# Attention recurrence: the value-minus-error step moves from the Pool engine to the Vector engine, with a double-buffered `pred` and adjusted waits

A Trainium2 kernel in raw Bass, reviewed for correctness before it was run.

## The reference

~~~python
import numpy as np
import jax
import jax.numpy as jnp
def _softmax(x, axis=-1):
    return jax.nn.softmax(x, axis=axis)
def _gelu(x):
    return jax.nn.gelu(x, approximate=True)
def _silu(x):
    return jax.nn.silu(x)
def _sigmoid(x):
    return jax.nn.sigmoid(x)
def _layernorm(x, axis=-1, eps=1e-05):
    m = jnp.mean(x, axis=axis, keepdims=True)
    v = jnp.var(x, axis=axis, keepdims=True)
    return (x - m) / jnp.sqrt(v + eps)
def _scatter_add(tgt, idx, src, axis=0):
    return tgt.at[idx].add(src)
def _segment_sum(src, seg, n):
    return jax.ops.segment_sum(src, seg, n)
kernel_name = 'mk_sandwich_d1_jaxref_r2_46a774'
def setup_inputs(seed: int=0):
    np.random.seed(seed)
    _w = jnp.asarray
    def _L0_attn_setup():
        import jax, jax.numpy as jnp
        import numpy as np
        from jax import lax
        B, T, D, H = (4, 2048, 512, 16)
        d = D // H
        key = jax.random.key(seed)
        k0, k1, k2, k3, k4 = jax.random.split(key, 5)
        s = 1.0 / np.sqrt(D)
        x = jax.random.normal(k0, (B, T, D), dtype=jnp.float32)
        Wv = jax.random.normal(k1, (D, D), dtype=jnp.float32) * s
        Wo = jax.random.normal(k2, (D, D), dtype=jnp.float32) * s
        Wg = jax.random.normal(k3, (H, D), dtype=jnp.float32) * s
        Wb = jax.random.normal(k4, (H, D), dtype=jnp.float32) * s
        return {'x': x, 'Wv': Wv, 'Wo': Wo, 'Wg': Wg, 'Wb': Wb}
    _L0_attn_in = _L0_attn_setup()
    def _L0_ffn_setup():
        import jax, jax.numpy as jnp
        import numpy as np
        LN_EPS = 0.001
        EPS = 1e-05
        QB = 128.0
        def ste_round(x):
            return x + jax.lax.stop_gradient(jnp.round(x) - x)
        key = jax.random.key(seed)
        k1, k2 = jax.random.split(key)
        x = jax.random.normal(k1, (4, 4096, 512), dtype=jnp.float32)
        weight = jax.random.normal(k2, (512, 512), dtype=jnp.float32) * 0.02
        ln_gamma = jnp.ones((512,), dtype=jnp.float32)
        ln_beta = jnp.zeros((512,), dtype=jnp.float32)
        return {'x': x, 'weight': weight, 'ln_gamma': ln_gamma, 'ln_beta': ln_beta}
    _L0_ffn_in = _L0_ffn_setup()
    _d = {'L0_attn_x': _L0_attn_in['x'], 'L0_attn_Wv': _L0_attn_in['Wv'], 'L0_attn_Wo': _L0_attn_in['Wo'], 'L0_attn_Wg': _L0_attn_in['Wg'], 'L0_attn_Wb': _L0_attn_in['Wb'], 'L0_ffn_weight': _L0_ffn_in['weight'], 'L0_ffn_ln_gamma': _L0_ffn_in['ln_gamma'], 'L0_ffn_ln_beta': _L0_ffn_in['ln_beta']}
    _x0 = _d['L0_attn_x']
    _d['L0_attn_x'] = jax.random.normal(jax.random.fold_in(jax.random.key(seed), 1), (4, 4096, 512), dtype=_x0.dtype)
    del _x0
    return _d
def reference(L0_attn_x, L0_attn_Wv, L0_attn_Wo, L0_attn_Wg, L0_attn_Wb, L0_ffn_weight, L0_ffn_ln_gamma, L0_ffn_ln_beta):
    def _L0_attn_ref(x, Wv, Wo, Wg, Wb):
        import jax, jax.numpy as jnp
        import numpy as np
        from jax import lax
        B, T, D, H = (4, 2048, 512, 16)
        d = D // H
        Bb, Tt, Dd = x.shape
        dd = Dd // H
        rk = x.reshape(Bb, Tt, H, dd)
        rk = rk / jnp.maximum(jnp.linalg.norm(rk, axis=-1, keepdims=True), 1e-12)
        wk = jnp.pad(rk[:, :-1], ((0, 0), (1, 0), (0, 0), (0, 0)))
        v = (x @ Wv.T).reshape(Bb, Tt, H, dd)
        gate = jax.nn.sigmoid(x @ Wg.T)
        beta = jax.nn.sigmoid(x @ Wb.T)
        def step(S, inp):
            rk_t, wk_t, v_t, g_t, b_t = inp
            pred = jnp.einsum('bhk,bhkd->bhd', wk_t, S)
            err = (v_t - pred) * b_t[..., None]
            S = S + wk_t[..., None] * err[..., None, :]
            o = jnp.einsum('bhk,bhkd->bhd', rk_t, S) * g_t[..., None]
            return (S, o)
        to_time = lambda a: jnp.moveaxis(a, 1, 0)
        xs = (to_time(rk), to_time(wk), to_time(v), to_time(gate), to_time(beta))
        S0 = jnp.zeros((Bb, H, dd, dd), x.dtype)
        _, out = lax.scan(step, S0, xs)
        out = jnp.moveaxis(out, 0, 1).reshape(Bb, Tt, Dd)
        return out @ Wo.T
    def _L0_ffn_ref(x, weight, ln_gamma, ln_beta):
        import jax, jax.numpy as jnp
        import numpy as np
        LN_EPS = 0.001
        EPS = 1e-05
        QB = 128.0
        def ste_round(x):
            return x + jax.lax.stop_gradient(jnp.round(x) - x)
        mu = jnp.mean(x, axis=-1, keepdims=True)
        var = jnp.var(x, axis=-1, keepdims=True)
        xn = (x - mu) * jax.lax.rsqrt(var + LN_EPS) * ln_gamma + ln_beta
        beta = jnp.mean(jnp.abs(weight))
        w_q = jnp.clip(ste_round(weight / (beta + EPS)), -1.0, 1.0)
        gamma = jnp.max(jnp.abs(xn))
        xq = jnp.clip(xn * QB / gamma, -QB + EPS, QB - EPS)
        y = jnp.einsum('bsd,du->bsu', xq, w_q)
        return y * (gamma * beta / QB)
    x = L0_attn_x
    x = x + _layernorm(_L0_attn_ref(_layernorm(x, axis=-1), L0_attn_Wv, L0_attn_Wo, L0_attn_Wg, L0_attn_Wb), axis=-1)
    x = x + _layernorm(_L0_ffn_ref(_layernorm(x, axis=-1), L0_ffn_weight, L0_ffn_ln_gamma, L0_ffn_ln_beta), axis=-1)
    return x
_drawn_inputs = setup_inputs
def setup_inputs(seed=0):
    import zlib
    import numpy as np
    out = dict(_drawn_inputs(seed))
    spreads = {'L0_ffn_ln_gamma': (1.0, 0.2), 'L0_ffn_ln_beta': (0.0, 0.1)}
    factors = {}
    for name, (base, spread) in spreads.items():
        noise = np.random.default_rng([zlib.crc32(name.encode()), seed]).standard_normal(out[name].shape)
        drawn = base * np.exp(spread * noise) if base else spread * noise
        out[name] = jnp.asarray(drawn.astype(out[name].dtype))
    for name, factor in factors.items():
        out[name] = (out[name] * factor).astype(out[name].dtype)
    return out
~~~

## The kernel before

This version passed the check below.

Parts that the change does not touch are left out, as marked.

~~~python
from contextlib import ExitStack
import concourse.bass as bass
from concourse import mybir
ALU = mybir.AluOpType
ACT = mybir.ActivationFunctionType
AX_X = mybir.AxisListType.X
F32 = mybir.dt.float32
F16 = mybir.dt.float16
I32 = mybir.dt.int32
RMAX = bass.bass_isa.ReduceOp.max
RADD = bass.bass_isa.ReduceOp.add
P = 128
B, T, D, H = 4, 4096, 512, 16
HD = D // H
C = P // B
KB = D // P
NT = T // C
BODY = 8
HALF = C // 2
LN_EPS = 1e-5
FFN_LN_EPS = 1e-3
QB, Q_EPS = 128.0, 1e-5
NORM2_MIN = 1e-24
LN_SHIFT = 40
G = 4
NG = NT // G
PARTS3 = ((0, 0), (0, 1), (1, 0))
def setup(nc, io, k):
    with ExitStack() as ctx:
        def sb(name, shape, dt=F32):
            return ctx.enter_context(nc.sbuf_tensor(name, shape, dt))
        def sem(name):
            return ctx.enter_context(nc.semaphore(name))
# ... lines 34 to 50 left out
        banks = [ctx.enter_context(nc.psum_tensor(f"sbank{i}", [P, D], F32)) for i in range(2)]
# ... lines 52 to 131 left out
        def _(dve):
# ... lines 133 to 165 left out
            dve.wait_ge(cmp_s, 2)
            dve.tensor_tensor(k["wq"][:, :, :], above[:, :, :], below[:, :, :], ALU.subtract).then_inc(wq_s, 1)
            dve.wait_ge(scaled, len(turns) + 1)
            dve.tensor_reduce(wo_sum[:, :], wt["o"][:, :, :], AX_X, ALU.add).then_inc(wo_summed, 1)
# ... lines 170 to 179 left out
            for n, (parts, full) in enumerate(pairs):
                dve.wait_ge(hi_s, n + 1)
                dve.tensor_tensor(parts[:, 1, :, :], full[:, :, :], parts[:, 0, :, :], ALU.subtract).then_inc(lo_s, 1)
            dve.wait_ge(lo_s, 3)
            dve.wait_ge(wq_s, 1)
LAG_LOAD = 12
LAG_STATS = 11
LAG_VAR = 10
LAG_XHAT = 9
LAG_TURN = 9
LAG_NORM = 8
LAG_V = 7
LAG_GRAM = 6
LAG_OUT = -1
LAG_Y = -2
LAG_RES = -3
LAG_STATS2 = -4
LAG_Z = -5
LAG_MAX = -6
FIRST, LAST = -LAG_LOAD, NT - 1 - LAG_MAX
def attention(nc, io, k):
    with ExitStack() as ctx:
        def sb(name, shape, dt=F32):
            return ctx.enter_context(nc.sbuf_tensor(name, shape, dt))
        def bank(name):
            return ctx.enter_context(nc.psum_tensor(name, [P, D], F32))
        def sem(name):
            return ctx.enter_context(nc.semaphore(name))
        x_in = sb("x_in", [P, 4, D])
        x_res = sb("x_res", [P, 4, D])
        ln_sum = sb("ln_sum", [P, 2])
        ln_mean = sb("ln_mean", [P, 4, 2])
        ln_var = sb("ln_var", [P, 2])
        ln_sc = sb("ln_sc", [P, 2, 4])
        unread = {(n, m): sb(f"unread_{n}_{m}", [P, D]) for n, m in (("ln", "sum"), ("ln", "var"), ("y", "var"), ("z", "var"))}
        x_hat = sb("x_hat", [P, 4, D])
        x_sq = sb("x_sq", [P, 2, D])
        xt = sb("xt", [P, 4, 2, KB, P], F16)
        ss = sb("ss", [P, 2, H])
        ss_raw = sb("ss_raw", [P, H])
        ss_ln = sb("ss_ln", [P, H])
        rn0 = sb("rn0", [P, 2, H])
        rn_t = sb("rn_t", [P, 2, H])
        rn = sb("rn", [P, 2, H])
        val = sb("val", [P, 8, D])
        g_exp = sb("g_exp", [P, 2, 2 * H])
        g_den = sb("g_den", [P, 2 * H])
        gates = sb("gates", [P, 8, 2 * H])
        gate = sb("gate", [P, 8, H])
        key = sb("key", [P, 2, D])
        key_t = sb("key_t", [P, 8, H, C])
        key_b = sb("key_b", [P, 8, D])
        b_mask = sb("b_mask", [P, 2, H, C])
        m_t = sb("m_t", [P, 2, H, C])
        sys = sb("sys", [P, 2, C, C])
        t_t = sb("t_t", [P, 2, 2, H, C])
        rhs = sb("rhs", [P, 2, D])
        err = sb("err", [P, 2, D])
        state = sb("state", [P, 2, D])
        pred = sb("pred", [P, D])
        o_g = sb("o_g", [P, 2, D])
        ot = sb("ot", [P, 2, 2, KB, P], F16)
        y_var = sb("y_var", [P, 2])
        y_sc = sb("y_sc", [P, 2, 4])
        x1 = sb("x1", [P, 4, D])
        z_sum = sb("z_sum", [P, 2])
        z_mean = sb("z_mean", [P, 4, 2])
        z_var = sb("z_var", [P, 2])
        z_sc = sb("z_sc", [P, 2, 5])
        z = sb("z", [P, 2, D])
        ps_elim, ps_ot, ps_v, ps_g = bank("ps_elim"), bank("ps_ot"), bank("ps_v"), bank("ps_g")
        ps_gram, ps_chain, ps_s, ps_y = bank("ps_gram"), bank("ps_chain"), bank("ps_s"), bank("ps_y")
        ps_xt = ps_gram
        most = (HALF - 1) * HALF
        prod = ps_elim[:, 0:2 * most].rearrange("p (r n) -> p r n", r=2)
        x_loaded = [sem(f"x_loaded{i}") for i in range(4)]
        res_loaded = [sem(f"res_loaded{i}") for i in range(4)]
        x1_stored = [sem(f"x1_stored{i}") for i in range(4)]
        gate_done = [sem(f"gate_done{i}") for i in range(8)]
        elim_prod = [sem(f"elim_prod{i}") for i in range(2)]
        elim_done = [sem(f"elim_done{i}") for i in range(2)]
        names = """first_gate ln_sums ln_mean ln_var ln_veps ln_rstd ln_scale xhat_done sq_done xt_psum xt_hi xt_lo
            ss_sum ss_done ln_done rn0_done rn_sq rn_half rn_done v_psum g_psum v_done gexp_done gden_done gates_done gate_moved
            key_done keyt_done keyb_done bmask_done gram_psum mt_done
            sys_done diag_done tt_done
            pred_psum rhs_done err_psum err_done s_psum state_done
            pred_done o_done ot_psum ot_hi ot_lo y_psum
            y_var y_veps y_rstd x1_done
            z_mean z_var z_gain z_veps z_rstd z_scale z_done z_kept
            max_done min_done""".split()
        s = {n: sem(n) for n in names}
        def spread(a):
            return a.unsqueeze(2).to_broadcast([P, H, HD])
        def heads(a):
            return a.rearrange("p (h e) -> p h e", h=H)
        def on(base, step, lag):
            n = times(base, BODY, step + lag)
            return n, (step + lag) % BODY, not isinstance(n, int) or 0 <= n < NT
        def upto(count):
            return min(count, NT) if isinstance(count, int) else count
        def times(base, many, more):
            return more if base is None else base * many + more
        def wait(eng, semaphore, count):
            if not isinstance(count, int) or count > 0:
                eng.wait_ge(semaphore, count)
        def quads(base, step, lag):
            return times(base, BODY // 4, (step + lag) // 4)
        def eights(base, step, lag):
            return times(base, BODY // 8, (step + lag) // 8)
        def run(eng, step):
            turns = (NT - LAG_LOAD) // BODY
            for j in range(FIRST, BODY):
                step(None, j)
            with eng.Fori(1, turns) as base:
# ... lines 294 to 308 left out
        def _(sp):
            def step(base, j):
# ... lines 311 to 317 left out
                if live:
                    wait(sp, s["gates_done"], n + 1)
                    sp.dma_start(gate[1:P, l, :], gates[0:P - 1, l, H:2 * H]).then_inc(s["gate_moved"], 16)
                    wait(sp, s["gate_moved"], n * 16 + 16)
                    if isinstance(n, int) and n == 0:
                        sp.wait_ge(s["first_gate"], 1)
                    sp.dma_start(gate[0:P:C, l, :], gates[C - 1:P:C, (l - 1) % 8, H:2 * H]).then_inc(gate_done[l], 16)
                n, l, live = on(base, j, 0)
                if live:
# ... lines 327 to 337 left out
        def _(pool):
            pool.memset(state[:, 0, :], 0.0).then_inc(s["state_done"], 1)
            pool.memset(gates[:, BODY - 1, :], 0.0).then_inc(s["first_gate"], 1)
            def step(base, j):
# ... lines 342 to 350 left out
                    pool.tensor_tensor(sc[:, 1:2], ln_mean[:, l % 4, 0:1], sc[:, 0:1], ALU.mult).then_inc(s["ln_scale"], 1)
                n, l, live = on(base, j, LAG_STATS2)
                if live:
                    wait(pool, s["x1_done"], n + 1)
                    wait(pool, s["z_var"], n - 3)
                    pool.tensor_tensor(z_mean[:, l % 4, :], z_sum[:, l % 2:l % 2 + 1].to_broadcast([P, 2]), k["mean_scales"][:, :],
                                       ALU.mult).then_inc(s["z_mean"], 1)
                n, l, live = on(base, j, LAG_STATS)
                if live:
                    wait(pool, s["ln_sums"], n + 1)
                    wait(pool, s["ln_var"], n - 3)
                    pool.tensor_tensor(ln_mean[:, l % 4, :], ln_sum[:, l % 2:l % 2 + 1].to_broadcast([P, 2]), k["mean_scales"][:, :],
                                       ALU.mult).then_inc(s["ln_mean"], 1)
                n, l, live = on(base, j, LAG_GRAM)
                if live:
                    wait(pool, s["gates_done"], n + 1)
                    wait(pool, s["mt_done"], n - 1)
                    wait(pool, s["s_psum"], n - 7)
                    beta = gates[:, l, 0:H]
                    pool.tensor_tensor(b_mask[:, l % 2, :, :], spread(beta),
                                       k["neg_mask"][:, :].unsqueeze(1).to_broadcast([P, H, C]), ALU.mult).then_inc(s["bmask_done"], 1)
                    pool.tensor_tensor(heads(key_b[:, l, :]), heads(key[:, l % 2, :]), spread(beta),
                                       ALU.mult).then_inc(s["keyb_done"], 1)
                n, l, live = on(base, j, LAG_RES)
                if live:
                    wait(pool, s["y_var"], n + 1)
                    wait(pool, s["x1_done"], n - 1)
                    sc = y_sc[:, l % 2, :]
                    pool.tensor_tensor(sc[:, 2:3], y_var[:, l % 2:l % 2 + 1], k["attn_eps"][:, :], ALU.add).then_inc(s["y_veps"], 1)
                    wait(pool, s["y_veps"], n + 1)
                    pool.tensor_tensor(sc[:, 0:1], sc[:, 2:3], k["neg_half"][:, :], ALU.pow).then_inc(s["y_rstd"], 1)
                n, l, live = on(base, j, LAG_V)
                if live:
                    wait(pool, s["rn_done"], n + 1)
                    wait(pool, s["keyt_done"], n - 1)
                    wait(pool, s["keyb_done"], n - 1)
                    pool.tensor_tensor(heads(key[:, l % 2, :]), heads(x_hat[:, l % 4, :]), spread(rn[:, l % 2, :]),
                                       ALU.mult).then_inc(s["key_done"], 1)
                n, l, live = on(base, j, LAG_Z)
                if live:
                    wait(pool, s["z_var"], n + 1)
                    wait(pool, s["z_done"], n - 1)
                    sc = z_sc[:, l % 2, :]
                    pool.tensor_tensor(sc[:, 2:3], z_var[:, l % 2:l % 2 + 1], k["z_gain"][:, :], ALU.mult).then_inc(s["z_gain"], 1)
                    wait(pool, s["z_gain"], n + 1)
                    pool.tensor_tensor(sc[:, 3:4], sc[:, 2:3], k["z_eps"][:, :], ALU.add).then_inc(s["z_veps"], 1)
                    wait(pool, s["z_veps"], n + 1)
                    pool.tensor_tensor(sc[:, 0:1], sc[:, 3:4], k["neg_half"][:, :], ALU.pow).then_inc(s["z_rstd"], 1)
                    wait(pool, s["z_rstd"], n + 1)
                    pool.tensor_tensor(sc[:, 1:2], z_mean[:, l % 4, 0:1], sc[:, 0:1], ALU.mult).then_inc(s["z_scale"], 1)
                    wait(pool, s["z_scale"], n + 1)
                    pool.tensor_copy(k["z_scale"][:, bass.ds(n * 2, 2)], sc[:, 0:2]).then_inc(s["z_kept"], 1)
                n, l, live = on(base, j, 0)
                if live:
                    wait(pool, s["err_done"], n + 1)
                    wait(pool, s["o_done"], n)
                    pool.tensor_tensor(pred[:, :], val[:, l, :], err[:, l % 2, :], ALU.subtract).then_inc(s["pred_done"], 1)
                    wait(pool, s["pred_done"], n + 1)
                    wait(pool, s["ot_psum"], n - 1)
                    wait(pool, gate_done[l], eights(base, j, 0) * 16 + 16)
                    pool.tensor_tensor(heads(o_g[:, l % 2, :]), heads(pred[:, :]), spread(gate[:, l, :]),
                                       ALU.mult).then_inc(s["o_done"], 1)
            run(pool, step)
        @block.scalar
        def _(act):
            def step(base, j):
                n, l, live = on(base, j, LAG_STATS)
                if live:
                    act.wait_ge(x_loaded[l % 4], quads(base, j, LAG_STATS) * 16 + 16)
                    wait(act, s["ln_sums"], n)
                    wait(act, s["ln_mean"], n - 1)
                    nc.scalar.activation(unread["ln", "sum"][:, :], x_in[:, l % 4, :], ACT.Copy,
                                         accum_out=ln_sum[:, l % 2:l % 2 + 1]).then_inc(s["ln_sums"], 1)
                n, l, live = on(base, j, LAG_RES)
                if live:
                    wait(act, s["y_psum"], n + 1)
                    wait(act, s["y_var"], n)
                    wait(act, s["y_veps"], n - 1)
                    nc.scalar.activation(unread["y", "var"][:, :], ps_y[:, :], ACT.Square, scale=D ** -0.5,
                                         accum_out=y_var[:, l % 2:l % 2 + 1]).then_inc(s["y_var"], 1)
                n, l, live = on(base, j, LAG_STATS2)
                if live:
                    wait(act, s["z_var"], n)
                    wait(act, s["z_mean"], n + 1)
                    wait(act, s["z_gain"], n - 1)
                    nc.scalar.activation(unread["z", "var"][:, :], x1[:, l % 4, :], ACT.Square, scale=D ** -0.5, bias=z_mean[:, l % 4, 1:2],
                                         accum_out=z_var[:, l % 2:l % 2 + 1]).then_inc(s["z_var"], 1)
                n, l, live = on(base, j, LAG_VAR)
                if live:
                    wait(act, s["ln_var"], n)
                    wait(act, s["ln_mean"], n + 1)
                    wait(act, s["ln_veps"], n - 1)
                    nc.scalar.activation(unread["ln", "var"][:, :], x_in[:, l % 4, :], ACT.Square, scale=D ** -0.5, bias=ln_mean[:, l % 4, 1:2],
                                         accum_out=ln_var[:, l % 2:l % 2 + 1]).then_inc(s["ln_var"], 1)
                n, l, live = on(base, j, LAG_XHAT)
                if live:
                    wait(act, s["ln_scale"], n + 1)
                    act.wait_ge(x_loaded[l % 4], quads(base, j, LAG_XHAT) * 16 + 16)
                    wait(act, s["xt_psum"], n - 3)
                    wait(act, s["key_done"], n - 3)
                    sc = ln_sc[:, l % 2, :]
                    nc.scalar.activation(x_hat[:, l % 4, :], x_in[:, l % 4, :], ACT.Identity,
                                         scale=sc[:, 0:1], bias=sc[:, 1:2]).then_inc(s["xhat_done"], 1)
                    wait(act, s["ss_sum"], n - 1)
                    nc.scalar.activation(x_sq[:, l % 2, :], x_in[:, l % 4, :], ACT.Square,
                                         scale=sc[:, 0:1], bias=sc[:, 1:2]).then_inc(s["sq_done"], 1)
                n, l, live = on(base, j, LAG_NORM)
                if live:
                    wait(act, s["ss_done"], n + 1)
                    wait(act, s["rn0_done"], n)
                    nc.scalar.activation(ss_ln[:, :], ss[:, l % 2, :], ACT.Ln, scale=float(2 ** LN_SHIFT)).then_inc(s["ln_done"], 1)
                    wait(act, s["ln_done"], n + 1)
                    wait(act, s["rn_done"], n - 1)
                    nc.scalar.activation(rn0[:, l % 2, :], ss_ln[:, :], ACT.Exp, scale=-0.5,
                                         bias=k["rn_bias"][:, 0:1]).then_inc(s["rn0_done"], 1)
                n, l, live = on(base, j, LAG_Z)
                if live:
                    wait(act, s["z_scale"], n + 1)
                    wait(act, s["max_done"], n)
                    wait(act, s["min_done"], n)
                    wait(act, s["x1_done"], n + 1)
                    sc = z_sc[:, l % 2, :]
                    nc.scalar.activation(z[:, l % 2, :], x1[:, l % 4, :], ACT.Identity,
                                         scale=sc[:, 0:1], bias=sc[:, 1:2]).then_inc(s["z_done"], 1)
                n, l, live = on(base, j, LAG_V)
                if live:
                    wait(act, s["v_psum"], n + 1)
                    wait(act, s["o_done"], n - 7)
                    wait(act, s["rhs_done"], n - 7)
                    nc.scalar.activation(val[:, l, :], ps_v[:, :], ACT.Copy).then_inc(s["v_done"], 1)
                n, l, live = on(base, j, 0)
                if live:
                    wait(act, s["err_psum"], n + 1)
                    wait(act, s["o_done"], n - 1)
                    wait(act, s["s_psum"], n - 1)
                    nc.scalar.activation(err[:, l % 2, :], ps_chain[:, :], ACT.Copy).then_inc(s["err_done"], 1)
                n, l, live = on(base, j, LAG_OUT)
                if live:
                    wait(act, s["ot_psum"], n + 1)
                    wait(act, s["y_psum"], n - 1)
                    nc.scalar.activation(ot[:, l % 2, 0, :, :].rearrange("p k t -> p (k t)"), ps_ot[:, :],
                                         ACT.Copy).then_inc(s["ot_hi"], 1)
                n, l, live = on(base, j, LAG_TURN)
                if live:
                    wait(act, s["xt_psum"], n + 1)
                    wait(act, s["g_psum"], n - 3)
                    last, most, src = later(l, 0)
                    nc.scalar.activation(last, src[:, :, :, 0:1], ACT.Copy)
                    nc.scalar.activation(most, src[:, :, :, 1:C], ACT.Copy).then_inc(s["xt_hi"], 1)
                n, l, live = on(base, j, LAG_V)
                if live:
                    wait(act, s["g_psum"], n + 1)
                    wait(act, s["gden_done"], n - 1)
                    nc.scalar.activation(g_exp[:, l % 2, :], ps_g[:, 0:2 * H], ACT.Exp,
                                         scale=k["gate_unit"][:, 0:1]).then_inc(s["gexp_done"], 1)
                n, l, live = on(base, j, 0)
                if live:
                    wait(act, s["s_psum"], n + 1)
                    wait(act, s["pred_psum"], n)
                    nc.scalar.activation(state[:, (l + 1) % 2, :], ps_s[:, :], ACT.Copy).then_inc(s["state_done"], 1)
            nc.scalar.preload_act_table_set("natural_log_exp_and_others")
            run(act, step)
        @block.vector
        def _(dve):
            def pair(base, j, ahead):
                q = j // 2 + ahead
                return times(base, BODY // 2, q), base is not None or 0 <= q < NT // 2, q % 2, times(base, BODY // 4, q // 2)
            def systems(base, j):
                q, live, r, _ = pair(base, j, 2)
                if live and j % 2 == 0:
                    wait(dve, s["mt_done"], q * 2 + 2)
                    wait(dve, s["tt_done"], q - 1)
                    dve.transpose(sys[:, r, :, :], m_t[:, :, :, :].rearrange("p a h i -> p i (a h)")).then_inc(s["sys_done"], 1)
            def diagonal(base, j):
                q, live, r, _ = pair(base, j, 2)
                if live and j % 2 == 0:
                    dve.wait_ge(s["sys_done"], q + 1)
                    flat = sys[:, r, :, :].rearrange("p i k -> p (i k)")
                    dve.memset(flat[:, 0:C * C:C + 1], 1.0).then_inc(s["diag_done"], 1)
            def solve(base, j, part):
                lo, hi = (1, 8) if j % 2 == 0 else (8, HALF)
                mine = range(lo + (hi - lo) * part // 3, lo + (hi - lo) * (part + 1) // 3)
                for c in mine:
                    old, young = (pair(base, j, 1), c + HALF - 1), (pair(base, j, 2), c)
                    for (q, live, r, before), c in (old, young):
                        if not live:
                            continue
                        shape = [P, C - 1 - c, c]
# ... lines 539 to 552 left out
            def solved(base, j):
                q, live, r, before = pair(base, j, 1)
                if live and j % 2 == 1:
                    dve.wait_ge(elim_done[r], before * (C - 2) + (C - 2))
                    wait(dve, s["err_psum"], q * 2 - 2)
                    dve.transpose(t_t[:, r, :, :, :].rearrange("p a h i -> p i (a h)"), sys[:, r, :, :]).then_inc(s["tt_done"], 1)
            dve.memset(k["z_ends"][:, 0, :], -3.0e38).then_inc(s["max_done"], 1)
            dve.memset(k["z_ends"][:, 1, :], 3.0e38).then_inc(s["min_done"], 1)
            def step(base, j):
                n, l, live = on(base, j, 0)
                if live:
                    wait(dve, s["pred_psum"], n + 1)
                    wait(dve, s["v_done"], n + 1)
                    wait(dve, s["err_psum"], n - 1)
                    dve.tensor_tensor(rhs[:, l % 2, :], val[:, l, :], ps_chain[:, :], ALU.subtract).then_inc(s["rhs_done"], 1)
                systems(base, j)
                diagonal(base, j)
# ... lines 570 to 574 left out
                    wait(dve, s["rn_half"], n)
                    dve.tensor_tensor(t[:, 0, :], y, y, ALU.mult).then_inc(s["rn_sq"], 1)
                m, k_l, k_live = on(base, j, LAG_TURN)
                if k_live:
                    wait(dve, s["sq_done"], m + 1)
                    wait(dve, s["ss_done"], m)
                    dve.tensor_reduce(ss_raw[:, :], heads(x_sq[:, k_l % 2, :]), AX_X, ALU.add).then_inc(s["ss_sum"], 1)
                if live:
                    wait(dve, s["rn_sq"], n + 1)
                    wait(dve, s["rn_done"], n)
                    dve.scalar_tensor_tensor(out=t[:, 1, :], in0=t[:, 0, :], scalar=-0.5, in1=ss[:, l % 2, :],
                                             op0=ALU.mult, op1=ALU.mult).then_inc(s["rn_half"], 1)
                if k_live:
                    wait(dve, s["ss_sum"], m + 1)
                    wait(dve, s["ln_done"], m - 1)
                    wait(dve, s["rn_half"], m - 1)
                    dve.tensor_scalar(ss[:, k_l % 2, :], ss_raw[:, :], NORM2_MIN, None, ALU.max).then_inc(s["ss_done"], 1)
                if live:
                    wait(dve, s["rn_half"], n + 1)
                    wait(dve, s["key_done"], n - 1)
                    dve.scalar_tensor_tensor(out=rn[:, l % 2, :], in0=t[:, 1, :], scalar=1.5, in1=y,
                                             op0=ALU.add, op1=ALU.mult).then_inc(s["rn_done"], 1)
                m, m_l, m_live = on(base, j, LAG_GRAM)
                if m_live:
                    wait(dve, s["gram_psum"], m + 1)
                    wait(dve, s["bmask_done"], m + 1)
                    wait(dve, s["sys_done"], times(base, BODY // 2, (j + LAG_GRAM) // 2))
                    flat = m_t[:, m_l % 2, :, :].rearrange("p h i -> p (h i)")
                    dve.tensor_tensor(flat, ps_gram[:, :], b_mask[:, m_l % 2, :, :].rearrange("p h i -> p (h i)"),
                                      ALU.mult).then_inc(s["mt_done"], 1)
                n, l, live = on(base, j, LAG_RES)
                if live:
                    wait(dve, s["z_done"], n - 3)
                    if not isinstance(n, int) or n >= 4:
                        dve.wait_ge(x1_stored[l % 4], quads(base, j, LAG_RES) * 16)
                    dve.wait_ge(res_loaded[l % 4], quads(base, j, LAG_RES) * 16 + 16)
                    wait(dve, s["y_rstd"], n + 1)
                    wait(dve, s["z_mean"], n - 1)
                    dve.scalar_tensor_tensor(out=x1[:, l % 4, :], in0=ps_y[:, :], scalar=y_sc[:, l % 2, 0:1], in1=x_res[:, l % 4, :],
                                             op0=ALU.mult, op1=ALU.add, accum_out=z_sum[:, l % 2:l % 2 + 1]).then_inc(s["x1_done"], 1)
                solve(base, j, 1)
                n, l, live = on(base, j, LAG_MAX)
                if live:
                    wait(dve, s["z_done"], n + 1)
                    dve.wait_ge(s["max_done"], n + 1)
                    dve.tensor_tensor(k["z_ends"][:, 0, :], z[:, l % 2, :], k["z_ends"][:, 0, :], ALU.max).then_inc(s["max_done"], 1)
                    dve.wait_ge(s["min_done"], n + 1)
                    dve.tensor_tensor(k["z_ends"][:, 1, :], z[:, l % 2, :], k["z_ends"][:, 1, :], ALU.min).then_inc(s["min_done"], 1)
                o, o_l, o_live = on(base, j, LAG_OUT)
                if o_live:
                    wait(dve, s["ot_hi"], o + 1)
                    wait(dve, s["y_psum"], o - 1)
                    dve.tensor_tensor(ot[:, o_l % 2, 1, :, :].rearrange("p k t -> p (k t)"), ps_ot[:, :],
                                      ot[:, o_l % 2, 0, :, :].rearrange("p k t -> p (k t)"), ALU.subtract).then_inc(s["ot_lo"], 1)
                n, l, live = on(base, j, LAG_TURN)
                if live:
                    wait(dve, s["xt_hi"], n + 1)
                    wait(dve, s["g_psum"], n - 3)
                    (last_hi, most_hi, src), (last, most, _) = later(l, 0), later(l, 1)
                    dve.tensor_tensor(last, src[:, :, :, 0:1], last_hi, ALU.subtract)
                    dve.tensor_tensor(most, src[:, :, :, 1:C], most_hi, ALU.subtract).then_inc(s["xt_lo"], 1)
                n, l, live = on(base, j, LAG_V)
                if live:
                    wait(dve, s["key_done"], n + 1)
                    wait(dve, s["pred_psum"], n - 7)
                    wait(dve, s["gram_psum"], n - 7)
                    dve.transpose(key_t[:, l, :, :], heads(key[:, l % 2, :])).then_inc(s["keyt_done"], 1)
                n, l, live = on(base, j, LAG_V)
                if live:
                    wait(dve, s["gexp_done"], n + 1)
                    wait(dve, s["gates_done"], n)
                    dve.tensor_scalar(g_den[:, :], g_exp[:, l % 2, :], 1.0, None, ALU.add).then_inc(s["gden_done"], 1)
                if live:
                    wait(dve, s["gden_done"], n + 1)
                    wait(dve, gate_done[(l + 1) % 8], eights(base, j, LAG_V + 1) * 16)
                    wait(dve, s["keyb_done"], n - 7)
                    wait(dve, s["o_done"], n - 7)
                    dve.reciprocal(gates[:, l, :], g_den[:, :]).then_inc(s["gates_done"], 1)
                solve(base, j, 2)
                solved(base, j)
            run(dve, step)
        @block.tensor
        def _(pe):
            def blocks():
                for h in range(H):
                    for b in range(B):
                        yield h, slice(C * b, C * b + C), slice(HD * h, HD * h + HD)
            def chain_ready(base, j):
                n, l, live = on(base, j, 0)
                if live:
                    wait(pe, s["state_done"], n + 1)
                    wait(pe, s["keyt_done"], n + 1)
            def error_ready(base, j):
                n, l, live = on(base, j, 0)
                if live:
                    wait(pe, s["tt_done"], times(base, BODY // 2, j // 2 + 1))
                    wait(pe, s["rhs_done"], n + 1)
            def gram_ready(base, j):
                n, l, live = on(base, j, LAG_GRAM)
                if live:
                    wait(pe, s["xt_lo"], upto(times(base, BODY, j + LAG_TURN)))
                    wait(pe, s["keyt_done"], n + 1)
            def update_ready(base, j):
                n, l, live = on(base, j, 0)
                if live:
                    wait(pe, s["keyb_done"], n + 1)
                    wait(pe, s["err_done"], n + 1)
            def project(out, lhs, weights, steps):
                for i in steps:
                    kb, (a, w) = i // 3, PARTS3[i % 3]
                    last = pe.matmul(out, lhs[:, a, kb, :], weights[:, w, kb, :], start=(i == 0), stop=(i == 3 * KB - 1))
                return last
            WHOLE = 3 * KB
            PART = WHOLE // 2
            def step(base, j):
                n, l, live = on(base, j, 0)
                if live:
                    if not on(base, j - 1, LAG_Y)[2]:
                        chain_ready(base, j)
                    for h, q, e in blocks():
                        last = pe.matmul(ps_chain[q, e], key_t[q, l, h, :], state[q, l % 2, e], start=True, stop=True)
                    last.then_inc(s["pred_psum"], 1)
                v, v_l, v_live = on(base, j, LAG_V)
                if v_live:
                    wait(pe, s["v_done"], v)
                    wait(pe, s["xt_lo"], upto(v + 2))
                    project(ps_v[:, :], xt[:, v_l % 4], k["wv"], range(PART - 1))
                gram_ready(base, j)
                if v_live:
                    project(ps_v[:, :], xt[:, v_l % 4], k["wv"], range(PART - 1, PART))
                n, l, live = on(base, j, LAG_GRAM)
                if live:
                    for h, q, e in blocks():
                        last = pe.matmul(ps_gram[q, e], key_t[q, l, h, :], key_t[q, l, h, :], start=True, stop=True)
                    last.then_inc(s["gram_psum"], 1)
                if v_live:
                    project(ps_v[:, :], xt[:, v_l % 4], k["wv"], range(PART, WHOLE - 1))
                error_ready(base, j)
                if v_live:
                    project(ps_v[:, :], xt[:, v_l % 4], k["wv"], range(WHOLE - 1, WHOLE)).then_inc(s["v_psum"], 1)
                n, l, live = on(base, j, 0)
                if live:
                    for h, q, e in blocks():
                        last = pe.matmul(ps_chain[q, e], t_t[q, l // 2 % 2, l % 2, h, :], rhs[q, l % 2, e], start=True, stop=True)
                    last.then_inc(s["err_psum"], 1)
                n, l, live = on(base, j, LAG_OUT)
                if live:
                    wait(pe, s["ot_lo"], n)
                    wait(pe, s["o_done"], n + 1)
                    for kb in range(KB):
                        last = pe.transpose(ps_ot[:, P * kb:P * kb + P], o_g[:, l % 2, P * kb:P * kb + P], k["ident"][:, :])
                    last.then_inc(s["ot_psum"], 1)
                n, l, live = on(base, j, LAG_TURN)
# ... lines 728 to 747 left out
                if live:
                    for h, q, e in blocks():
                        last = pe.matmul(ps_s[q, e], key_b[q, l, e], err[q, l % 2, e],
                                         start=(isinstance(n, int) and n == 0 and h == 0), stop=True, skip_group_check=True)
                    last.then_inc(s["s_psum"], 1)
# ... lines 753 to 757 left out
FLAG_LOAD = 5
FLAG_Z = 3
FLAG_T = 2
FLAG_CLIP = 1
FBODY = 8
def feed_forward(nc, io, k):
    with ExitStack() as ctx:
        def sb(name, shape, dt=F32):
            return ctx.enter_context(nc.sbuf_tensor(name, shape, dt))
        def sem(name):
            return ctx.enter_context(nc.semaphore(name))
# ... lines 769 to 792 left out
        ps_z = [ctx.enter_context(nc.psum_tensor(f"ps_z{i}", [P, G * P], F32)) for i in range(KB)]
        ps_f = [ctx.enter_context(nc.psum_tensor(f"ps_f{i}", [P, D], F32)) for i in range(G)]
# ... lines 795 to 892 left out
        def _(dve):
# ... lines 894 to 939 left out
            def step(base, j):
# ... lines 941 to 962 left out
                if live:
                    dve.wait_ge(s["f_hi"], g + 1)
                    wait(dve, s["f_y"], (g - 1) * G)
                    dve.tensor_tensor(xq[:, r % 2, 1, :, :], uc[:, :, :], xq[:, r % 2, 0, :, :], ALU.subtract).then_inc(s["f_lo"], 1)
                sums(base, j, 0, 2)
            run(dve, step)
# ... lines 969 to 993 left out
def build(nc, x, Wv, Wo, Wg, Wb, Wf, gamma, beta, out):
    io = dict(x=x, Wv=Wv, Wo=Wo, Wg=Wg, Wb=Wb, Wf=Wf, gamma=gamma, beta=beta, out=out)
    with ExitStack() as ctx:
        def sb(name, shape, dt=F32):
            return ctx.enter_context(nc.sbuf_tensor(name, shape, dt))
        k = dict(
# ... lines 1000 to 1008 left out
            x1_dram=nc.dram_tensor("x1_scratch", (NT, P, D), F32).ap(),
# ... lines 1010 to 1013 left out
_INS = ["L0_attn_x", "L0_attn_Wv", "L0_attn_Wo", "L0_attn_Wg", "L0_attn_Wb", "L0_ffn_weight", "L0_ffn_ln_gamma", "L0_ffn_ln_beta"]
def kernel(**inputs):
# ... lines 1016 to 1021 left out
    for name in _INS:
        a = _np.ascontiguousarray(inputs[name])
        arrays[f"in_{name}"] = a
        args.append(nc.dram_tensor(f"in_{name}", a.shape, _mybir.dt.from_np(a.dtype), kind="ExternalInput").ap())
    out = nc.dram_tensor("out_0", (B, T, D), F32, kind="ExternalOutput").ap()
# ... lines 1027 to 1030 left out
~~~

## The change

The change takes the subtraction that forms `pred` off the Pool engine's path. The Vector engine now computes `val - ps_chain` straight from PSUM, so it need not wait for the Scalar engine's `err` copy in SBUF. `pred` gets two slots so that the Vector engine can run ahead of Pool's gating multiply. The tensor engine waits on `pred_done` before it overwrites `ps_chain`, and the Scalar engine drops a wait that protected a Pool read which no longer exists.

~~~diff
--- before.py
+++ after.py
@@ -235,9 +235,9 @@
         t_t = sb("t_t", [P, 2, 2, H, C])
         rhs = sb("rhs", [P, 2, D])
         err = sb("err", [P, 2, D])
         state = sb("state", [P, 2, D])
-        pred = sb("pred", [P, D])
+        pred = sb("pred", [P, 2, D])
         o_g = sb("o_g", [P, 2, D])
         ot = sb("ot", [P, 2, 2, KB, P], F16)
         y_var = sb("y_var", [P, 2])
         y_sc = sb("y_sc", [P, 2, 4])
@@ -401,15 +401,12 @@
                     wait(pool, s["z_scale"], n + 1)
                     pool.tensor_copy(k["z_scale"][:, bass.ds(n * 2, 2)], sc[:, 0:2]).then_inc(s["z_kept"], 1)
                 n, l, live = on(base, j, 0)
                 if live:
-                    wait(pool, s["err_done"], n + 1)
-                    wait(pool, s["o_done"], n)
-                    pool.tensor_tensor(pred[:, :], val[:, l, :], err[:, l % 2, :], ALU.subtract).then_inc(s["pred_done"], 1)
                     wait(pool, s["pred_done"], n + 1)
                     wait(pool, s["ot_psum"], n - 1)
                     wait(pool, gate_done[l], eights(base, j, 0) * 16 + 16)
-                    pool.tensor_tensor(heads(o_g[:, l % 2, :]), heads(pred[:, :]), spread(gate[:, l, :]),
+                    pool.tensor_tensor(heads(o_g[:, l % 2, :]), heads(pred[:, l % 2, :]), spread(gate[:, l, :]),
                                        ALU.mult).then_inc(s["o_done"], 1)
             run(pool, step)
         @block.scalar
         def _(act):
@@ -480,9 +477,8 @@
                     nc.scalar.activation(val[:, l, :], ps_v[:, :], ACT.Copy).then_inc(s["v_done"], 1)
                 n, l, live = on(base, j, 0)
                 if live:
                     wait(act, s["err_psum"], n + 1)
-                    wait(act, s["o_done"], n - 1)
                     wait(act, s["s_psum"], n - 1)
                     nc.scalar.activation(err[:, l % 2, :], ps_chain[:, :], ACT.Copy).then_inc(s["err_done"], 1)
                 n, l, live = on(base, j, LAG_OUT)
                 if live:
@@ -625,8 +621,13 @@
                     wait(dve, s["ot_hi"], o + 1)
                     wait(dve, s["y_psum"], o - 1)
                     dve.tensor_tensor(ot[:, o_l % 2, 1, :, :].rearrange("p k t -> p (k t)"), ps_ot[:, :],
                                       ot[:, o_l % 2, 0, :, :].rearrange("p k t -> p (k t)"), ALU.subtract).then_inc(s["ot_lo"], 1)
+                n, l, live = on(base, j, 0)
+                if live:
+                    wait(dve, s["err_psum"], n + 1)
+                    wait(dve, s["o_done"], n - 1)
+                    dve.tensor_tensor(pred[:, l % 2, :], val[:, l, :], ps_chain[:, :], ALU.subtract).then_inc(s["pred_done"], 1)
                 n, l, live = on(base, j, LAG_TURN)
                 if live:
                     wait(dve, s["xt_hi"], n + 1)
                     wait(dve, s["g_psum"], n - 3)
@@ -661,8 +662,9 @@
                         yield h, slice(C * b, C * b + C), slice(HD * h, HD * h + HD)
             def chain_ready(base, j):
                 n, l, live = on(base, j, 0)
                 if live:
+                    wait(pe, s["pred_done"], n)
                     wait(pe, s["state_done"], n + 1)
                     wait(pe, s["keyt_done"], n + 1)
             def error_ready(base, j):
                 n, l, live = on(base, j, 0)
~~~

## The check

The check is the build for the chip, then a run in the instruction-level simulator with its race detector on. The run must end, and the outputs must be finite and agree with the reference within bounds. The ways it can end:

A. it passes
B. a data race: two accesses to the same memory (SBUF, PSUM or DRAM) that nothing orders, a PSUM bank conflict among them
C. a semaphore race: a wait that different increments can meet, or an increment or clear that is not ordered with a wait and can change what the wait sees
D. deadlock or hang: instructions wait on each other for ever, whether the build finds the cycle, the simulator stops, or the run times out
E. NaN or inf turns up in an output or on the way
F. wrong values: finite, but they differ from the reference by more than the check allows
G. a read of memory that was never written or still holds another tile's data, or an access out of bounds
H. the build refuses the kernel: no space, an operand or instruction that the hardware rules do not allow, or a check of the builder such as low-precision accumulation
I. the chip stops the program with an error

## The review, before the run

**`ps_chain`, two readers (highest risk).** After the error matmuls, ACT runs `activation(err[:, l % 2, :], ps_chain[:, :], ACT.Copy)` behind `wait(act, s["err_psum"], n + 1)`. DVE now runs `tensor_tensor(pred[:, l % 2, :], val[:, l, :], ps_chain[:, :], ...)` behind the same `err_psum` count, not behind `err_done`. Both read all 128 partitions of one bank. The Trainium skill's PSUM page says that two engines on one bank and quadrant collide even when both only read, ACT with DVE included. The pair therefore needs an order.

For n >= 1 there is one, by accident of placement. Just before `pred`, DVE waits `ot_hi` at `o + 1` = n. ACT issues `ot_hi` for tile n-1 after the `err` copy of tile n in the same step. The kernel already relies on in-order completion within an engine, as with `last` and `most` under one `xt_hi`.

For n = 0, `o` = -1, so `o_live` is false and that wait is not emitted.
- The other ACT events DVE has waited for by then are `v_done`, the `sq_done` of tile 9 and, through the tile-8 norm work, `ln_done`/`rn0_done`. ACT issues all of them before `err` 0.
- `LAG_MAX` and `LAG_RES` are not live at step 0. `xt_hi` and `gexp_done` for this step come after `pred`.
- In the other direction, ACT's `err` 0 waits only for `err_psum` >= 1; its `s_psum` count is negative and skipped.

So `err` 0 and `pred` 0 are released by the same increment, with no edge either way. Real overlap is likely too. After the gram matmuls, DVE has the mask multiply and a third of a solve left. PE still has about half a projection plus 64 small error matmuls, so both readers are probably already waiting. No other ACT/DVE pair in the shown attention code is like this: `ps_ot`, `ps_xt` and `ps_y` are read by ACT first, and DVE follows through a data dependency.

**`ps_chain`, writers.** The next chain matmuls wait `pred_done` >= n, meaning tiles up to n-1 were read by DVE. `state_done` >= n+1 covers ACT, whose state copy follows its `err` copy. Error matmuls wait for `rhs_done`. Safe.

**`pred` slots.** Tile n reuses the slot of tile n-2, and `wait(dve, s["o_done"], n - 1)` covers Pool's read of it. Pool reads after `pred_done` >= n+1. Safe.

**`err` slots.** The only reader left is the state matmul, and `s_psum` >= n-1 covers tile n-2. Dropping `o_done` is sound.

**`val` slots.** Tile n+7 overwrites the slot of tile n-1. `o_done` >= n implies that `pred` n-1 finished, and `rhs_done` is also waited. DVE already waited `v_done` in `rhs`.

**`o_g` and `gate`.** `ot_psum` n-1 and `gate_done[l]` are unchanged.

**Deadlock.** DVE's `pred` n needs `err_psum` n+1. PE reaches that with `xt_lo` and `keyt_done` from DVE's previous step and `rhs` n from earlier in this step. Chain n+1 needs `pred` n, which depends on nothing PE does later. At n = 0 the wait count is 0 and is skipped. No cycle was found.

**Semaphores.** `pred_done` has a single producer, one increment per tile, and is monotonic over 32 tiles. Its producer moves from Pool to DVE entirely.

**Space and operand rules.** `pred` grows by 2 KiB per partition; the attention buffers come to about 156 KiB before constants, which should fit. The new instruction has one PSUM input and one SBUF input, the same form as `rhs`.

**Numerics.** The fp32 value is the same as before, read from PSUM instead of its fp32 copy. Nothing unwritten is read.

The least trustworthy place is `wait(dve, s["err_psum"], n + 1)` before the new subtraction, at tile 0. Waiting on `err_done` would order the two reads. The remaining doubt is whether the detector counts two reads of one bank.

A 0.31, B 0.60, C 0.01, D 0.03, E 0.01, F 0.01, G 0.01, H 0.01, I 0.01

Forecast: B

## The result

The version failed with a data race.

~~~text
PsumBankConflict: PSUM bank conflict (core 0): DVE READ(ps_chain) and the earlier Activation READ(ps_chain) both use PSUM bank 5, partitions 0-31, and nothing orders them: the earlier instruction is Activation instruction #105 and engine DVE is only synchronized with Activation instructions through #103. Two engines may not access one 2048-byte PSUM bank within the same 32-partition quadrant at the same time, reads included and whether or not their bytes overlap (here partitions 0-127 on Activation and 0-127 on DVE): the bank is one single-ported RAM per partition and the hardware does not arbitrate. On trn2 the NEFF runs to completion and NRT reports TRAINIUM_NC_ERROR_TYPE_PSUM_COLLISION (NRT_EXEC_COMPLETED_WITH_ERR, code 1004), a colliding read can return corrupted data and a colliding Activation or DVE write is mostly dropped; measured for every pairing of a PE write, an Activation read or write and a DVE read or write in one block, clean across quadrants and across banks. Order the two with a semaphore wait, or put them on different banks. (neuron-cc's scheduler fences such pairs, in a pass concourse does not run; Tile serializes the accesses to each PSUM bank.)
Prior Instruction I-2519 : ACT Activation wait:S[err_psum]>=1 out=[dt.float32@err_set:[[1024, 128], [1, 512]]] in=[dt.float32@ps_chain_set:[[512, 128], [1, 512]], 0, 1, 0] func=ActivationFunctionType.Copy  update:S[err_done]++1
Current Instruction I-4486 : DVE TensorTensor wait:S[err_psum]>=1 out=[dt.float32@pred_set:[[1024, 128], [1, 512]]] in=[dt.float32@val_set:[[4096, 128], [1, 512]], dt.float32@ps_chain_set:[[512, 128], [1, 512]]] op=AluOpType.subtract  update:S[pred_done]++1
~~~

## The repair

A later version passed the same check. Against the failing version:

~~~diff
--- before.py
+++ after.py
@@ -618,19 +618,19 @@
                     dve.tensor_tensor(k["z_ends"][:, 1, :], z[:, l % 2, :], k["z_ends"][:, 1, :], ALU.min).then_inc(s["min_done"], 1)
                 o, o_l, o_live = on(base, j, LAG_OUT)
                 if o_live:
                     wait(dve, s["ot_hi"], o + 1)
                     wait(dve, s["y_psum"], o - 1)
                     dve.tensor_tensor(ot[:, o_l % 2, 1, :, :].rearrange("p k t -> p (k t)"), ps_ot[:, :],
                                       ot[:, o_l % 2, 0, :, :].rearrange("p k t -> p (k t)"), ALU.subtract).then_inc(s["ot_lo"], 1)
                 n, l, live = on(base, j, 0)
                 if live:
-                    wait(dve, s["err_psum"], n + 1)
+                    wait(dve, s["err_done"], n + 1)
                     wait(dve, s["o_done"], n - 1)
                     dve.tensor_tensor(pred[:, l % 2, :], val[:, l, :], ps_chain[:, :], ALU.subtract).then_inc(s["pred_done"], 1)
                 n, l, live = on(base, j, LAG_TURN)
                 if live:
                     wait(dve, s["xt_hi"], n + 1)
                     wait(dve, s["g_psum"], n - 3)
                     (last_hi, most_hi, src), (last, most, _) = later(l, 0), later(l, 1)
                     dve.tensor_tensor(last, src[:, :, :, 0:1], last_hi, ALU.subtract)
                     dve.tensor_tensor(most, src[:, :, :, 1:C], most_hi, ALU.subtract).then_inc(s["xt_lo"], 1)
~~~

## Why

**The fault.** After the error matmuls, two engines read the whole of `ps_chain`, and both are released by the same increment.

- ACT copies it: `wait(act, s["err_psum"], n + 1)`, then `nc.scalar.activation(err[:, l % 2, :], ps_chain[:, :], ACT.Copy)`.
- DVE, since the change, subtracts it: `wait(dve, s["err_psum"], n + 1)`, then `dve.tensor_tensor(pred[:, l % 2, :], val[:, l, :], ps_chain[:, :], ALU.subtract)`.

Each read waits for the writer, PE. Neither waits for the other reader. Before the change, Pool did this subtraction from `err` in SBUF behind `err_done`, so ACT alone read this bank after the error matmuls. The other DVE read of `ps_chain`, in `rhs`, comes before them, because PE waits for `rhs_done`.

**Which trip.** Both instructions in the message carry `wait:S[err_psum]>=1`. The count is `n + 1`, so n = 0, which is step 0 of the unrolled prologue (`base` is None).

At later tiles a neighbouring block happens to supply an edge. Just before `pred`, DVE executes `wait(dve, s["ot_hi"], o + 1)` with o = n - 1, so it waits for `ot_hi` >= n. In the same step ACT issues the copy that raises `ot_hi` to n after its `err` copy of tile n. At n = 0, `on(None, 0, LAG_OUT)` gives o = -1. `o_live` is false and the wait does not exist.

ACT's other waits do not help either. Its `s_psum` count is n - 1 = -1, which `wait` skips. The checker therefore finds that DVE "is only synchronized with Activation instructions through #103", while the `err` copy is #105.

**The repair.** One line changes: `wait(dve, s["err_psum"], n + 1)` becomes `wait(dve, s["err_done"], n + 1)`. `err_done` is incremented by ACT's copy itself, so DVE reads the bank only after that copy has completed, at every tile and with no help from `ot_hi`. The order after PE is kept, because ACT's n+1st copy waits for `err_psum` >= n + 1 before it runs.

No cycle is added. ACT's copy needs `err_psum` n + 1 and `s_psum` n - 1, and neither needs `pred` of tile n. This cures the fault; it does not hide it from the checker. The two reads now have a real order.

The rest of the change stands unaltered in the version that passed, so it is not the cause:

- the second slot of `pred`;
- Pool's shortened block;
- the `o_done` wait dropped on ACT;
- `wait(pe, s["pred_done"], n)` in `chain_ready`.

That last wait guards PE's next write into the bank. It says nothing about the two readers.

**What is not settled.** The failing run gives one report, at tile 0. That tiles 1 and up were ordered is read from the code, not run on its own. How far the two reads would overlap in time, and what the added wait costs, are not shown.

## On a chip

Yes, if the two reads overlap in time, which one shared releasing increment makes possible but no run here timed. The Trainium skill's page on PSUM reports that a ScalarE read and a VectorE read of one bank and quadrant raised the collision error in every measured execute, with status 1004 and readers mostly getting wrong data. The tool message names the same status and says that a colliding read can return corrupted data.

## The review in hindsight

The review forecast B and named the right pair, bank and trip. The deciding step was to put a number into the neighbouring wait: "For n = 0, `o` = -1, so `o_live` is false and that wait is not emitted." It had first shown that this same `ot_hi` wait orders every later tile, so it did not stop at the steady state. It also gave the repair that later passed: "Waiting on `err_done` would order the two reads."

One real flaw lies in the odds. It kept 0.31 on a pass because of "whether the detector counts two reads of one bank". The check as stated lists a PSUM bank conflict among data races, and the page the review cites counts reads against reads. That doubt deserved less weight. It also miscounts the trips: with `C` = 32, `NT = T // C` is 4096 // 32 = 128 tiles, not 32, though the forecast did not rest on that number. Its remark that both readers "are probably already waiting" is an estimate that no run confirms.

## What to carry to other kernels

When an operand moves from an SBUF copy back to the PSUM bank it was copied from, list every engine that reads that bank. Two readers that both wait on the writer's semaphore are still unordered with each other, and the PSUM rule counts read against read. Make the second reader wait on the first reader's completion. If the only edge comes from a neighbouring pipeline block, evaluate that block at the first trips, where a lag may make it not live.
